# A change to a kernel

A Trainium2 kernel in Tile. Each change is traced through the code before it is run; then its result is given, and at the end why.

## The inputs

From the reference program:

~~~python
kernel_name = 'mk_metaformer_d4_conv_nhwc96_8481a1'
~~~

The reference program's inputs, by name, type and shape:

~~~text
x: float32 [4, 64, 64, 96]
L0_conv_ln_gamma: float32 [96]
L0_conv_ln_beta: float32 [96]
L0_conv_W_in: float32 [96, 4896]
L0_conv_b_in: float32 [4896]
L0_conv_W_out: float32 [96, 96]
L0_conv_b_out: float32 [96]
L0_ffn_W1: float32 [384, 96]
L0_ffn_b1: float32 [384]
L0_ffn_W2: float32 [96, 384]
L0_ffn_b2: float32 [96]
L1_conv_in_proj_w: float32 [384, 96]
L1_conv_conv_w: float32 [192, 1, 3, 3]
L1_conv_conv_b: float32 [192]
L1_conv_x_proj_weight: float32 [4, 38, 192]
L1_conv_dt_projs_weight: float32 [4, 192, 6]
L1_conv_dt_projs_bias: float32 [4, 192]
L1_conv_A_logs: float32 [768, 16]
L1_conv_Ds: float32 [768]
L1_conv_out_norm_w: float32 [192]
L1_conv_out_norm_b: float32 [192]
L1_conv_out_proj_w: float32 [96, 192]
L1_ffn_W1: float32 [384, 96]
L1_ffn_b1: float32 [384]
L1_ffn_W2: float32 [96, 384]
L1_ffn_b2: float32 [96]
L2_conv_in_proj_w: float32 [384, 96]
L2_conv_conv_w: float32 [192, 1, 3, 3]
L2_conv_conv_b: float32 [192]
L2_conv_x_proj_weight: float32 [4, 38, 192]
L2_conv_dt_projs_weight: float32 [4, 192, 6]
L2_conv_dt_projs_bias: float32 [4, 192]
L2_conv_A_logs: float32 [768, 16]
L2_conv_Ds: float32 [768]
L2_conv_out_norm_w: float32 [192]
L2_conv_out_norm_b: float32 [192]
L2_conv_out_proj_w: float32 [96, 192]
L2_ffn_W1: float32 [384, 96]
L2_ffn_b1: float32 [384]
L2_ffn_W2: float32 [96, 384]
L2_ffn_b2: float32 [96]
L3_conv_in_proj_w: float32 [384, 96]
L3_conv_conv_w: float32 [192, 1, 3, 3]
L3_conv_conv_b: float32 [192]
L3_conv_x_proj_w: float32 [4, 38, 192]
L3_conv_dt_w: float32 [4, 192, 6]
L3_conv_dt_b: float32 [4, 192]
L3_conv_A_logs: float32 [768, 16]
L3_conv_Ds: float32 [768]
L3_conv_ln_g: float32 [192]
L3_conv_ln_b: float32 [192]
L3_conv_out_proj_w: float32 [96, 192]
L3_ffn_W1: float32 [384, 96]
L3_ffn_b1: float32 [384]
L3_ffn_W2: float32 [96, 384]
L3_ffn_b2: float32 [96]
~~~

## The kernel

This version passes the check below. Parts that the changes do not touch are left out, as marked.

~~~python
from contextlib import ExitStack
import numpy as np
import concourse.bass as bass
import concourse.tile as tile
from concourse import mybir
from concourse._compat import with_exitstack
from concourse.masks import make_identity
F32 = mybir.dt.float32
F16 = mybir.dt.float16
BF16 = mybir.dt.bfloat16
F8 = mybir.dt.float8e5
AF = mybir.ActivationFunctionType
ALU = mybir.AluOpType
NB = 4
HW = 64
L = HW * HW
C = 96
NS = 16
DI = 192
R = 6
HID = 4 * C
T = 1024
MM = 512
G = MM // 128
NSTRIP = L // MM
SR = MM // HW
NSEG = L // T
PAD = HW + 2
CHUNKS = (((0, 0), (64, 1)), ((64, 0), (0, 1)), ((128, 0), (128, 1)))
NB3 = 96
NC2 = 2 * NS
XPW = NB3 + 2 * R
W_IN = 0
W_OUT = W_IN + 6 * 128
W_CW = W_OUT + 2 * C
W_CB = W_CW + 9 + 6
W_DTB = W_CB + 2
W_AL = W_DTB + 6
W_DS = W_AL + 6 * NS
W_LN = W_DS + 6
W_XP = W_LN + 4
W_SSM = W_XP + 6 * XPW
LG, LQ = C // 32, NS // 4
LT = LG * LQ
L0_GATE = 2 * C
L0_OUT = L0_GATE + C
L0_BIAS = L0_OUT + C
L0_BO = L0_BIAS + 3 * LT + 2 + 3
L0_N = L0_BO + C
F_W2 = HID
F_B1 = F_W2 + 3 * C
F_B2 = F_B1 + 3
F_N = F_B2 + C
class InOrder:
    def __init__(self, tc, engine):
        self.tc, self.engine, self.last = tc, engine, None
    def __getattr__(self, name):
        f = getattr(self.engine, name)
        def call(*a, **k):
            ins = f(*a, **k).ins
            if self.last is not None:
                self.tc.add_manual_dep(
                    ins,
                    self.last,
                    mybir.DependencyInfo(mybir.DependencyClass.NoSync, mybir.DependencyReason.DATA),
                    reason="in order",
                )
            self.last = ins.name
        return call
class Chain:
    def __init__(self, gen, need=False):
        self.gen, self.need, self.done = gen, need, False
@with_exitstack
def metaformer(ctx: ExitStack, tc: tile.TileContext, x, l0_ab, l0_rest, ssm, ffn, out):
    nc = tc.nc
    pe, act, dve, pool, sp = (
        InOrder(tc, e) for e in (nc.tensor, nc.scalar, nc.vector, nc.gpsimd, nc.sync)
    )
    pools = {
        n: ctx.enter_context(tc.tile_pool(name=f"sb{n}", bufs=n)) for n in (1, 2, 3, 4, 5, 6, 13)
    }
    dram = ctx.enter_context(tc.tile_pool(name="dram", bufs=6, space=bass.MemoryType.DRAM))
    pbc = ctx.enter_context(tc.tile_pool(name="pbc", bufs=2, space=bass.MemoryType.PSUM))
    def sb(bufs, tag, shape, dtype=F32):
        return pools[bufs].tile(shape, dtype, tag=tag, name=tag)
    def const(name, shape, dtype=F32):
        return pools[1].tile(shape, dtype, name=name)
    wides = []
    def wide():
        return wides[0].tile([128, T], F32, tag="bc", name="bc")
    banks = {"free": 2, "back": 0, "pool": pbc}
    def bank(name):
        banks["free"] -= 1
        return banks["pool"].tile([128, MM], F32, tag="ps", name=name)
    def release():
        banks["back"] += 1
    def settle():
        banks["free"] += banks["back"]
        banks["back"] = 0
    def exp_and_ln():
        act.preload_act_table_set("natural_log_exp_and_others")
    def pump(chain):
        if chain is None or chain.done:
            return False
        if callable(chain.need):
            if not chain.need():
                return False
        elif chain.need and banks["free"] < 1:
            return False
        try:
            chain.need = next(chain.gen)
        except StopIteration:
            chain.done = True
        return True
    def drain(chain, others=lambda: None, until=lambda: False):
        while chain is not None and not chain.done and not until():
            if not pump(chain):
                others()
            settle()
    exp_and_ln()
    ident = const("ident", [128, 128])
    make_identity(nc, ident)
    twice = const("twice", [128, 128])
# ... lines 124 to 127 left out
    stacked = twice[:, 0:64]
# ... lines 129 to 147 left out
    for layer in range(4):
# ... lines 149 to 159 left out
    class Norm:
        def __init__(self):
            t = sb(13, "norm", [128, 3, G])
            self.v, self.r, self.nm = (t[:, i, :] for i in range(3))
        def measure(self, src, width, e):
            st = sb(5, "st", [128, G, 6])
            mv = sb(5, "mv", [128, G, 2])
# ... lines 167 to 176 left out
        def settle(self):
            act.activation(self.r, self.r, AF.Exp, scale=-0.5)
            yield
            refine(self.r, self.v)
            pool.tensor_tensor(self.nm, self.nm, self.r, ALU.mult)
    def refine(r, v):
        t = sb(5, "t", [128, G])
        pool.tensor_tensor(t, r, r, ALU.mult)
        pool.tensor_tensor(t, t, v, ALU.mult)
        pool.tensor_scalar(t, t, -0.5, 1.5, ALU.mult, ALU.add)
        pool.tensor_tensor(r, r, t, ALU.mult)
    def normalise(dst, src, width, r, nm):
        for g in range(G):
            act.activation(
                dst[:, g, 0:width],
                src[:, g, 0:width],
                AF.Identity,
                bias=nm[:, g : g + 1],
                scale=r[:, g : g + 1],
            )
    def transpose_strip(ps, src, lo, hi):
        for g in range(G):
            pe.transpose(ps[0 : hi - lo, 128 * g : 128 * g + 128], src[:, g, lo:hi], ident)
    def tokens(d, s):
        return d[s * MM : (s + 1) * MM, :].rearrange("(g p) c -> p g c", p=128)
    class Weights:
        def __init__(self, layer):
            self.layer, self.xp = layer, None
            self.w = sb(2, "w", [128, W_XP])
            sp.dma_start(out=self.w, in_=ssm[layer - 1, :, 0:W_XP])
        def derive(self):
            w = self.w
            self.decay = sb(2, "decay", [128, 6 * NS])
            act.activation(self.decay, w[:, W_AL:W_DS], AF.Exp)
            dve.tensor_scalar(self.decay, self.decay, -1.0, None, ALU.mult)
            skip = sb(2, "skip", [128, 3])
            dve.tensor_tensor(skip, w[:, W_DS : W_DS + 3], w[:, W_DS + 3 : W_DS + 6], ALU.add)
            self.skip = sb(2, "skipd", [128, 3, 64])
            for c in range(3):
                dve.tensor_scalar(self.skip[:, c, :], stacked, skip[:, c : c + 1], None, ALU.mult)
        def load_xp(self):
            if self.xp is None:
                self.xp = sb(1, "xp", [128, 6 * XPW])
                sp.dma_start(out=self.xp, in_=ssm[self.layer - 1, :, W_XP:W_SSM])
        def derive_taps(self, some):
            if 0 in some:
                self.lo = sb(1, "tap_lo", [128, 9, 128])
                self.hi = sb(1, "tap_hi", [128, 6, 128])
            for t in some:
                src, dst = (ident, self.lo[:, t, :]) if t < 9 else (twice, self.hi[:, t - 9, :])
                act.activation(dst, src, AF.Copy, scale=self.w[:, W_CW + t : W_CW + t + 1])
    weights = {}
    class Image:
        pass
    def join_orders(im, s, hold):
        yr, yc = hold["in"].pop(s)
        if s + 1 < NSTRIP:
            load_y(im, s + 1, hold)
        cols_a, part_c = hold["cols"]
        yt = sb(2, "yt", [128, G, DI])
        def join(ps, g):
            t0, r0 = 128 * g, SR * s + 2 * g
            o, hi = ps[:, g % 2, 0:128], ps[:, g % 2, 128:DI]
            pe.matmul(o, yr[:, t0 : t0 + 128], ident, start=True, stop=False)
            for r in range(2):
                v = cols_a.rearrange("p (c r) -> p r c", r=HW)[:, r0 + r, :]
                pe.matmul(o[64 * r : 64 * r + 64], v, ident, start=False, stop=True)
            yield
            pe.matmul(hi, yc[:, t0 : t0 + 128], ident[0:64, 0:64], start=True, stop=False)
            for r in range(2):
                for k in range(2):
                    p = slice(64 * k, 64 * k + 64)
                    v = part_c.rearrange("p (c r) -> p r c", r=HW)[p, r0 + r, :]
                    q = 64 * r + 32 * k
                    pe.matmul(
                        hi[q : q + 32], v, ident[p, p], start=False, stop=True, tile_position=(64 * k, q)
                    )
        for pair in range(2):
            ps = bank("y_t")[:, 0 : 2 * DI].rearrange("p (g c) -> p g c", g=2)
            yield from join(ps, 2 * pair)
            yield
            yield from join(ps, 2 * pair + 1)
            yield
            act.copy(yt[:, 2 * pair : 2 * pair + 2, :], ps)
            release()
            yield pair == 0
        yield
# ... lines 264 to 266 left out
    def mixer_out(im, layer, s, hold):
        w = weights[layer].w
        yt, norm = hold.pop(("y", s))
        zl, zh, xr = load_z(im, s)
# ... lines 271 to 293 left out
        ps = bank("out_proj")
# ... lines 295 to 308 left out
    def load_x(im, s):
        xr = sb(2, "xr", [128, G, C])
        sp.dma_start(out=xr, in_=tokens(im.x, s))
        return xr
    def load_y(im, s, hold):
        t = slice(s * MM, (s + 1) * MM)
        yr, yc = sb(3, "pad0", [128, MM]), sb(3, "pad1", [64, MM])
        sp.dma_start(out=yc, in_=im.y[2, 0:64, t])
        sp.dma_start(out=yr[0:64], in_=im.y[0, 0:64, t])
        sp.dma_start(out=yr[64:128], in_=im.y[1, 0:64, t])
        hold["in"][s] = yr, yc
    def load_z(im, s):
        t = slice(s * MM, (s + 1) * MM)
        zl, zh = sb(2, "zl", [128, MM]), sb(2, "zh", [64, MM])
        sp.dma_start(out=zl, in_=im.z[0:128, t])
        sp.dma_start(out=zh, in_=im.z[128:DI, t])
        return zl, zh, load_x(im, s)
    def measure_x(im, s, hold):
        x1 = load_x(im, s)
        yield
        yield
        norm = Norm()
        yield from norm.measure(x1, C, 1e-5)
        hold["x", s] = x1, norm
    def feed_forward(im, layer, s, hold, dst):
        w1, w2, b = ffw[layer]
        x1, norm = hold.pop(("x", s))
# ... lines 336 to 341 left out
        ps = bank("ff_xt")
# ... lines 343 to 367 left out
        ps = bank("ff_y")
# ... lines 369 to 404 left out
        ps = bank("in_xt")
# ... lines 406 to 410 left out
    def project_in(im, layer, s, hold):
        w, xt = weights[layer].w, hold["xt"]
        pads = [sb(3, f"pad{i}", [128, SR + 2, PAD]) for i in range(2)]
        before = hold["pads"].get(s - 1)
        for i, p in enumerate(pads):
# ... lines 416 to 418 left out
            if s == 0:
                pool.memset(p[0:m, 0, :], 0.0)
            if s == NSTRIP - 1:
                pool.memset(p[0:m, SR + 1, :], 0.0)
        hold["pads"][s] = pads
        inner = slice(1, 1 + HW)
        for i, p in enumerate(pads):
            yield True
            ps = bank("in_proj")
            pe.matmul(ps, w[0:C, W_IN + 128 * i : W_IN + 128 * i + 128], xt, start=True, stop=True)
            yield
            v = ps.rearrange("p (h w) -> p h w", w=HW)
            m = 128 if i == 0 else 64
            act.copy(p[0:m, 1 : 1 + SR, inner], v[0:m])
            if i == 1:
                act.copy(p[64:128, 0:SR, inner], v[64:128])
            if before is not None:
                act.copy(before[i][0:m, SR + 1, inner], v[0:m, 0, :])
                act.copy(p[0:m, 0, inner], before[i][0:m, SR, inner])
            release()
        zs = []
        for i, m in ((0, 128), (1, 64)):
            yield True
            o = W_IN + 256 + 128 * i
            ps = bank("z")
            pe.matmul(ps[0:m], w[0:C, o : o + m], xt, start=True, stop=True)
            yield
            z = sb(2, "zl" if i == 0 else "zh", [m, MM])
            act.copy(z, ps[0:m])
            release()
            zs.append(z)
        hold["z"][s] = zs
    def take_in(im, layer, s, hold):
        yield from normalise_in(im, s, hold)
        yield
        yield from project_in(im, layer, s, hold)
    def gate_z(im, s, hold):
        if s < NSTRIP:
            for z in hold["z"][s]:
                act.activation(z, z, AF.Silu)
    def store_z(im, s, hold):
        if s < NSTRIP:
            t = slice(s * MM, (s + 1) * MM)
            for z, a in zip(hold["z"].pop(s), (0, 128)):
                sp.dma_start(out=im.z[a : a + z.shape[0], t], in_=z)
    def convolve(im, layer, s, hold):
        lo, hi = hold["pads"].pop(s)
        taps = weights[layer]
        w = taps.w
        raw = []
        groups = (
            [(taps.lo[:, t, :], lo[:, t // 3 : t // 3 + SR, t % 3 : t % 3 + HW]) for t in range(9)],
            [(taps.hi[:, t, :], hi[:, 0:SR, t : t + HW]) for t in range(3)]
            + [(taps.hi[0:64, 3 + t, :], hi[0:64, 2 : 2 + SR, t : t + HW]) for t in range(3)],
        )
        for i, group in enumerate(groups):
            ps = bank("conv")
            for at, (lhs, rhs) in enumerate(group):
                pe.matmul(ps, lhs, rhs, start=at == 0, stop=at == len(group) - 1)
                yield
            v = sb(1, f"u{i}", [128, MM])
            act.copy(v, ps)
            release()
            yield i == 0
            raw.append(v)
        for i, v in enumerate(raw):
            act.activation(v, v, AF.Silu, bias=w[:, W_CB + i : W_CB + i + 1])
        gate_z(im, s + 1, hold)
        exp_and_ln()
        yield
        yield
        store_z(im, s + 1, hold)
        t = slice(s * MM, (s + 1) * MM)
        cols_a, part_c = hold["cols"]
        sp.dma_start(out=im.u[0, 0:64, t], in_=raw[0][0:64])
        sp.dma_start(out=im.u[1, 0:64, t], in_=raw[0][64:128])
        sp.dma_start(out=im.u[2, 0:64, t], in_=raw[1][0:64])
        for p, src, dst, c0, nc_ in (
            (slice(0, 128), raw[0], cols_a, 0, HW),
            (slice(0, 64), raw[1], part_c, 0, HW // 2),
            (slice(64, 128), raw[1], part_c, HW // 2, HW // 2),
        ):
            pool.tensor_copy(
                dst[p].rearrange("p (c r) -> p r c", r=HW)[:, SR * s : SR * s + SR, :],
                src[p].rearrange("p (r c) -> p r c", c=HW)[:, :, c0 : c0 + nc_],
            )
            if p.start or p.stop == 128:
                yield
        if s == NSTRIP - 1:
            yield
            sp.dma_start(out=im.u[1, 64:128, :], in_=cols_a[0:64])
            sp.dma_start(out=im.u[0, 64:128, :], in_=cols_a[64:128])
            for k in range(2):
                sp.dma_start(
                    out=im.u[2, 64:128, k * L // 2 : (k + 1) * L // 2],
                    in_=part_c[64 * k : 64 * k + 64],
                )
    def between(im, layer, dst=None):
        hold = {"in": {}, "pads": {}, "z": {}}
        new = dram.tile([L, C], F32, tag="x", name="x") if dst is None else dst
        def columns():
            return sb(1, "cols_a", [128, L]), sb(1, "part_c", [128, L // 2])
        def first():
            if layer:
                cols_a, part_c = hold["cols"] = columns()
                sp.dma_start(out=cols_a[0:64], in_=im.y[1, 64:128, :])
                sp.dma_start(out=cols_a[64:128], in_=im.y[0, 64:128, :])
# ... lines 526 to 534 left out
        done = {"y": 0, "x": 0, "end": 0}
        def joins():
            for s in range(NSTRIP):
                yield lambda: done["x"] > s - 2
                yield True
                yield from join_orders(im, s, hold)
                done["y"] += 1
        def mixers():
            for s in range(NSTRIP):
                yield lambda: done["end"] > s - 2 and (layer == 0 or done["y"] > s)
                if layer:
                    yield from mixer_out(im, layer, s, hold)
                else:
                    yield from measure_x(im, s, hold)
                done["x"] += 1
        def feeds():
            for s in range(NSTRIP):
                yield lambda: done["x"] > s
                yield from feed_forward(im, layer, s, hold, new)
                done["end"] += 1
        yield [Chain(f()) for f in (feeds, mixers, joins)[: 3 if layer else 2]]
        if dst is not None:
            return
        def second():
            if layer + 1 not in weights:
                weights[layer + 1] = Weights(layer + 1)
                for _ in range(4):
                    yield
                weights[layer + 1].derive()
                for t in range(0, 15, 3):
                    yield
                    weights[layer + 1].derive_taps(range(t, t + 3))
            im.x = new
            im.u = dram.tile([3, 128, L], F32, tag="u", name="u")
            im.z = dram.tile([DI, L], F32, tag="z", name="z")
            hold["cols"] = columns()
            hold["in"][0] = load_x(im, 0)
            yield
            yield
        yield [Chain(second())]
        done = {"in": 0, "out": 0}
        def takes():
            for s in range(NSTRIP):
                yield lambda: done["out"] > s - 3
                yield from take_in(im, layer + 1, s, hold)
                done["in"] += 1
        def convolves():
            yield lambda: done["in"] > 0
            gate_z(im, 0, hold)
            exp_and_ln()
            yield
            yield
            store_z(im, 0, hold)
            for s in range(NSTRIP):
                yield lambda: done["in"] > min(s + 1, NSTRIP - 1)
                yield True
                yield from convolve(im, layer + 1, s, hold)
                done["out"] += 1
        yield [Chain(f()) for f in (convolves, takes)]
    class Job:
        def __init__(self, rounds, rate=1.4):
            self.rounds, self.rate, self.credit = rounds, rate, 0.0
            self.chains, self.done = [], False
        def step(self):
            self.credit = min(self.credit + self.rate, 3.0)
            while self.credit >= 1 and not self.done:
                self.credit -= 1
                while not self.done and all(c.done for c in self.chains):
                    self.chains = next(self.rounds, None)
                    self.done = self.chains is None
                if self.done:
                    break
                for c in self.chains:
                    pump(c)
        def finish(self):
            while not self.done:
                self.step()
                settle()
    class Item:
        def __init__(self, im, layer, d, seg, chunk):
            self.im, self.layer, self.d, self.seg, self.chunk = im, layer, d, seg, chunk
            self.first, self.last = (seg == 0, seg == NSEG - 1) if d == 0 else (seg == NSEG - 1, seg == 0)
    class Segment:
        pass
    def load_segment(item):
        sg = Segment()
        t = slice(item.seg * T, (item.seg + 1) * T)
        sg.steps = False
        sg.us = [sb(4, "u", [128, T]) for _ in range(3)]
        for c in range(3):
            sp.dma_start(out=sg.us[c], in_=item.im.u[c, :, t])
        weights[item.layer].load_xp()
        sg.bs = sb(2, "bs", [NB3, T], BF16)
        sg.cs = dram.tile([NC2, T], F32, tag="cs", name="cs")
        return sg
    def prepare_segment(item, sg):
        xp = weights[item.layer].xp
        rows = sg.rows = sb(1, "rows", [128, T])
        for k in range(2):
            cols = slice(k * MM, (k + 1) * MM)
            ps = bank("x_proj")
            for c in range(3):
                o = (3 * item.d + c) * XPW
                pe.matmul(
                    ps[0:XPW], xp[:, o : o + XPW], sg.us[c][:, cols], start=c == 0, stop=c == 2
                )
                if c:
                    yield
            bs = sg.bs[:, cols]
            act.copy(rows[0:XPW, cols], ps[0:XPW])
            sg.steps = k == 1
            act.copy(bs[0:32], ps[0:32])
            yield
            rem = rows[64:96, cols]
            dve.tensor_tensor(rem, ps[0:32], bs[0:32], ALU.subtract)
            release()
            yield
            for p in (32, 64):
                act.copy(bs[p : p + 32], rem)
            yield k == 0
        sp.dma_start(out=sg.cs, in_=rows[NC2 : 2 * NC2])
        pool.tensor_tensor(sg.bs[64:96], rows[64:96], sg.bs[64:96], ALU.subtract)
    def prepare_chunk(item):
        w, sg = weights[item.layer].w, item.sg
        i = 3 * item.d + item.chunk
        bias = w[:, W_DTB + i : W_DTB + i + 1]
        f = w[NB3 : NB3 + 2 * R, W_IN + 128 * i : W_IN + 128 * (i + 1)]
        delta, du = sb(2, "delta", [128, T]), sb(2, "du", [128, T])
        for k in range(2):
            cols = slice(k * MM, (k + 1) * MM)
            ps = bank("dt_proj")
            pe.matmul(ps, f, sg.rows[NB3 : NB3 + 2 * R, cols], start=True, stop=True)
            yield
            act.activation(delta[:, cols], ps, AF.Identity, bias=bias)
            release()
            yield k == 0
        act.activation(delta, delta, AF.Softplus)
        exp_and_ln()
        yield
        yield
        pool.tensor_tensor(du, delta, sg.us[item.chunk], ALU.mult)
        item.delta, item.du = delta, du
    def next_segment(items):
        sg = load_segment(items[0])
        for i in items:
            i.sg = sg
        yield
        yield
        yield True
        yield from prepare_segment(items[0], sg)
    def scans(stages, jobs, pac):
        items = [
            Item(im, layer, d, seg if d == 0 else NSEG - 1 - seg, chunk)
            for im, layer in stages
            for d in range(2)
            for seg in range(NSEG)
            for chunk in range(3)
        ]
        at = lambda q: items[q] if 0 <= q < len(items) else None
        sg = load_segment(items[0])
        for i in items[:3]:
            i.sg = sg
        drain(Chain(prepare_segment(items[0], sg), True))
        drain(Chain(prepare_chunk(items[0]), True))
        tiles = [(i, n) for i in items for n in range(NS)]
        last = len(tiles) - 1
        live = {}
        carries = {}
        per = 2 * NSEG * 3
        def start(i):
            if i.first:
                carries[i.chunk] = sb(2, f"carry{i.chunk}", [128, NS])
                pool.memset(carries[i.chunk], 0.0)
            i.carry = carries[i.chunk]
        def c_rows(k):
            i, n = tiles[k]
            c = live[k, "c"] = sb(6, "c", [128, T])
            for half in range(2):
                row = NS * half + n
                sp.dma_start(
                    out=c[64 * half : 64 * half + 64],
                    in_=i.sg.cs[row : row + 1, :].to_broadcast([64, T]),
                )
        def decays(k):
            i, n = tiles[k]
            da = live[k, "da"] = sb(3, "da", [128, T])
            at = (3 * i.d + i.chunk) * NS + n
            act.activation(da, i.delta, AF.Exp, scale=weights[i.layer].decay[:, at : at + 1])
        def b_rows(k):
            i, n = tiles[k]
            b = live[k, "b"] = wide()
            for half in range(2):
                cols = slice(half * MM, (half + 1) * MM)
                pe.matmul(
                    b[:, cols], sel[:, n, :], i.sg.bs[:, cols], start=True, stop=True
                )
        def scan(k, beside):
# ... lines 732 to 735 left out
            h = live[k, "h"] = sb(4, "h", [128, T])
            step = slice(None, None, -1 if i.d else 1)
            dve.tensor_tensor_scan(
                h[:, step],
                da[:, step],
                b[:, step],
                initial=i.carry[:, n : n + 1],
# ... lines 743 to 745 left out
        def carry(k):
            i, n = tiles[k]
            if not i.last:
                end = 0 if i.d else T - 1
                act.copy(i.carry[:, n : n + 1], live[k, "h"][:, end : end + 1])
        def times_c(k):
            i, n = tiles[k]
            c = live[k, "c"]
            pool.tensor_tensor(c, live.pop((k, "h")), c, ALU.mult)
        def add_quarters(i, v, lhs, start, stop):
            for k in range(2):
                for j in range(2):
                    p = slice(64 * j, 64 * j + 64)
                    o = 64 * (j ^ k)
                    pe.matmul(
                        i.acc[o : o + 64, j * MM : (j + 1) * MM],
                        lhs[p],
                        v[p, k * MM : (k + 1) * MM],
                        start=start,
                        stop=stop,
                        tile_position=(64 * j, o),
                    )
        def accumulate(k):
            i, n = tiles[k]
            h = live.pop((k, "c"))
            if n == 0:
                i.acc = pac.tile([128, T], F32, tag="acc", name="acc")
                if i.d == 0:
                    add_quarters(i, i.sg.us[i.chunk], weights[i.layer].skip[:, i.chunk, :], True, False)
                else:
                    add_quarters(i, i.yf, stacked, True, False)
            add_quarters(i, h, stacked, False, n == NS - 1)
        def take(i):
            i.y = sb(2, "y", [128, T])
            act.copy(i.y, i.acc)
        def store(i):
            for j in range(2):
                for k in range(2):
                    o = 64 * (j ^ k)
                    t = i.seg * T + k * MM
                    sp.dma_start(
                        out=i.im.y[i.chunk, 64 * j : 64 * j + 64, t : t + MM],
                        in_=i.y[o : o + 64, j * MM : (j + 1) * MM],
                    )
        chain = segment = None
        start(items[0])
        c_rows(0)
        c_rows(1)
        decays(0)
        decays(1)
        b_rows(0)
        working = []
        def work():
            while working and working[0].done:
                working.pop(0)
            if working:
                working[0].step()
        for k in range(last + 5):
            q, n = divmod(k, NS)
            if k <= last:
                item = items[q]
                nxt = at(q + 1)
                if n == 0:
                    if q % per == 0:
                        item.im.y = dram.tile([3, 128, L], F32, tag="y", name="y")
                        working += jobs[q // per]
                    if item.chunk == 2:
                        drain(segment, work, lambda: nxt.sg.steps)
                    chain = Chain(prepare_chunk(nxt), True) if nxt is not None else None
                if item.chunk == 1 and n == 4 and at(q + 2) is not None:
                    if q % per == per - 2:
                        for job in jobs[q // per][:1]:
                            while not job.done:
                                work()
                                settle()
                    segment = Chain(next_segment(items[q + 2 : q + 5]))
                if n == 8 and nxt is not None:
                    start(nxt)
                if n == 8 and nxt is not None and nxt.d == 1:
                    nxt.yf = sb(2, "y", [128, T])
                    sp.dma_start(out=nxt.yf, in_=nxt.im.y[nxt.chunk, :, nxt.seg * T : (nxt.seg + 1) * T])
            def beside():
                pump(chain)
                pump(segment)
                if n == 13:
                    drain(chain, work)
                    if item.chunk == 2:
                        drain(segment, work)
                work()
            full = items[(k - 4) // NS] if k >= 4 and (k - 4) % NS == NS - 1 else None
            if full is not None:
                take(full)
            if 0 <= k - 1 <= last:
                carry(k - 1)
            if k + 2 <= last:
                c_rows(k + 2)
                decays(k + 2)
            if k + 1 <= last:
                b_rows(k + 1)
            if 0 <= k - 1 <= last:
                times_c(k - 1)
            if k <= last:
                scan(k, beside)
            if full is not None:
                store(full)
            if 0 <= k - 3 <= last:
                accumulate(k - 3)
            settle()
        while working:
            work()
            settle()
    def gated(images, job, pac):
        blocks = [sb(4, "u", [128, T]) for _ in range(4)] + [sb(2, "w", [128, T])]
        for i, v in enumerate(blocks):
            n = min(T, 3 * LT * 128 - i * T)
            sp.dma_start(out=v[0:C, 0:n], in_=l0_ab[:, i * T : i * T + n])
        rest = blocks[-1][:, 3 * LT * 128 - 4 * T : T]
# ... lines 863 to 865 left out
        def block(kind, i):
            b = kind * LT + i
            return blocks[b // 8][0:C, b % 8 * 128 : b % 8 * 128 + 128]
        def col(i):
            return bias[:, i : i + 1]
        b_out = bias[:, L0_BO - L0_BIAS : L0_N - L0_BIAS]
        class Strip:
            pass
        def load(im, s):
            st = Strip()
            st.im, st.s = im, s
            st.xr = sb(2, "x1", [128, G, C])
            sp.dma_start(out=st.xr, in_=tokens(im.src, s))
            return st
        def prepare(st):
            norm, again = Norm(), Norm()
# ... lines 882 to 905 left out
            rows = sb(1, ("rows", "xp")[st.s % 2], [C, 2, MM])
# ... lines 907 to 943 left out
        def finish(st):
            y = sb(6, "c", [C, MM])
            dve.tensor_tensor(y, st.gate, acc[0:C], ALU.mult)
            xr = sb(2, "yt", [128, G, C])
            sp.dma_start(out=xr, in_=tokens(st.im.src, st.s))
            yield
            for g in range(G):
                pool.tensor_tensor(xr[:, g, :], xr[:, g, :], b_out, ALU.add)
            yield True
            ps = bank("l0_out")
            for g in range(G):
                pe.matmul(
                    ps[:, C * g : C * g + C],
                    y[:, 128 * g : 128 * g + 128],
                    rest[0:C, L0_OUT : L0_OUT + C],
                    start=True,
                    stop=True,
                )
            yield
            dve.tensor_tensor(
                xr, xr, ps[:, 0 : G * C].rearrange("p (g c) -> p g c", g=G), ALU.add
            )
            release()
            yield
            sp.dma_start(out=tokens(st.im.x, st.s), in_=xr)
        acc = pac.tile([128, MM], F32, tag="sum", name="sum")
# ... lines 970 to 973 left out
        def project(t):
            st, i = t["st"], t["i"]
            t["ab"] = wide()
            for kind in range(2):
                pe.matmul(
                    t["ab"][:, kind * MM : (kind + 1) * MM], block(kind, i), st.xn, start=True, stop=True
                )
        def recur(t):
            st, i, ab = t["st"], t["i"], t["ab"]
            g = i // LQ
            da = sb(3, "da", [128, T])[:, 0:MM]
            dve.scalar_tensor_tensor(da, ab[:, 0:MM], col(i), st.delta[g], ALU.add, ALU.mult)
            db = ab[:, MM:T]
            dve.scalar_tensor_tensor(db, db, col(LT + i), st.du[g], ALU.add, ALU.mult)
            h = t["h"] = sb(4, "h", [128, T])[:, 0:MM]
            dve.tensor_tensor_scan(
                h, da, db, initial=st.carry[:, i : i + 1], op0=ALU.mult, op1=ALU.add
            )
        def project_c(t):
            t["c"] = pac.tile([128, MM], F32, tag="c", name="c")
            pe.matmul(t["c"], block(2, t["i"]), t["st"].xn, start=True, stop=True)
        def times_c(t):
            st, i, h = t["st"], t["i"], t["h"]
            act.copy(st.carry[:, i : i + 1], h[:, MM - 1 : MM])
            c = sb(6, "c", [128, T])[:, 0:MM]
            act.activation(c, t["c"], AF.Identity, bias=col(2 * LT + i))
            pool.tensor_tensor(c, h, c, ALU.mult)
            t["h"] = c
        def accumulate(three):
            for t in three:
                g, q = divmod(t["i"], LQ)
                pe.matmul(
                    acc[32 * g : 32 * g + 32],
                    fold,
                    t["h"],
                    start=q == 0,
                    stop=q == LQ - 1,
                    tile_position=(0, 32 * g),
                )
        order = [LQ * g + q for q in range(LQ) for g in range(LG)]
        tiles = [(im, s, i) for im, s in strips for i in order]
        made = {}
        current, coming, carry = None, st, None
        def make(k):
# ... lines 1018 to 1021 left out
            if i == 0:
                drain(ahead, help_job)
                current = coming
                if s == 0:
                    carry = sb(2, "l0_carry", [128, LT])
                    pool.memset(carry, 0.0)
                    im.x = dram.tile([L, C], F32, tag="x", name="x")
                current.carry = carry
                ahead = None
                if k // LT + 1 < len(strips):
                    coming = load(*strips[k // LT + 1])
                    ahead = Chain(prepare(coming))
            made[k] = {"st": current, "i": i}
            project(made[k])
        def help_job():
            if job is not None and not job.done:
                job.step()
        make(0)
        for k in range(len(tiles) + 2):
            make(k + 1)
            if k < len(tiles):
                recur(made[k])
            if 0 <= k - 1 < len(tiles):
                project_c(made[k - 1])
                times_c(made[k - 1])
            if k > LG and (k - 2) % LG == LG - 1:
                three = [made.pop(j) for j in range(k - 1 - LG, k - 1)]
                accumulate(three)
                if three[-1]["i"] == LT - 1:
                    drain(ending, help_job)
                    ending = Chain(finish(three[-1]["st"]))
            for c in (ending, ahead, ahead, ahead):
                if c is not None:
                    pump(c)
            if k >= NSTRIP * LT and job is not None:
                job.step()
            settle()
        drain(ending, help_job)
        if job is not None:
            job.finish()
    images = [Image() for _ in range(NB)]
    for i, im in enumerate(images):
        im.src = x[i * L : (i + 1) * L, :]
        im.dst = out[i * L : (i + 1) * L, :]
    with tc.tile_pool(name="pbig", bufs=2, space=bass.MemoryType.PSUM) as wides_pool:
        wides.append(wides_pool)
        with tc.tile_pool(name="pl0", bufs=1, space=bass.MemoryType.PSUM) as pl0:
            gated(images, Job(between(images[0], 0), 2.6), pl0)
        stages = [(im, layer) for layer in range(1, 4) for im in images]
        jobs = []
        for at in range(len(stages)):
            jobs.append([])
            if at + 1 < len(stages):
                im, layer = stages[at + 1]
                jobs[-1].append(Job(between(im, layer - 1), 1.6))
            for im in {10: images[:2], 11: images[2:3]}.get(at, ()):
                jobs[-1].append(Job(between(im, 3, im.dst), 2.6))
        with tc.tile_pool(name="pac", bufs=1, space=bass.MemoryType.PSUM) as pac:
            scans(stages, jobs, pac)
    with tc.tile_pool(name="pend", bufs=6, space=bass.MemoryType.PSUM) as pend:
        banks.update(free=6, back=0, pool=pend)
        Job(between(images[-1], 3, images[-1].dst), 3).finish()
def _layer0(W_in, b_in, W_out, b_out, gamma, beta):
    o = 3 * C
    def tiles(v):
        v = v.reshape(*v.shape[:-2], LG, 32, LQ, 4)
        n = v.ndim
        v = v.transpose(*range(n - 4), n - 4, n - 2, n - 1, n - 3)
        return v.reshape(*v.shape[:-4], LT, 128)
    ab = tiles(W_in[:, o:].reshape(C, 3, C, NS)).reshape(C, 3 * LT * 128)
    rest = np.zeros((128, L0_N), np.float32)
    rest[:C, :L0_GATE] = np.concatenate([W_in[:, i * C : (i + 1) * C] for i in (2, 0)], 1)
    rest[:C, L0_GATE:L0_OUT] = W_in[:, C : 2 * C]
    rest[:C, L0_OUT:L0_BIAS] = W_out
    a = L0_BIAS + 3 * LT
    rest[:, L0_BIAS:a] = tiles(b_in[o:].reshape(3, C, NS)).reshape(3 * LT, 128).T
    rest[:C, a : a + 2] = np.stack([b_in[i * C : (i + 1) * C] for i in (2, 0)], 1)
    a += 2
    rest[:C, a : a + 3] = np.stack([b_in[C : 2 * C], gamma, beta], 1)
    rest[:, L0_BO:L0_N] = b_out
    return np.ascontiguousarray(ab), rest
def _chunks(v):
    v = v.reshape(2, 2, DI, -1)
    v = [np.concatenate([v[:, o, c : c + 64] for c, o in halves], 1) for halves in CHUNKS]
    return np.stack(v, 1).transpose(2, 0, 1, 3)
def _scan(in_w, conv_w, conv_b, xp_w, dt_w, dt_b, A_logs, Ds, ln_w, ln_b, out_w):
    w = np.zeros((128, W_SSM), np.float32)
    twice = np.r_[128:DI, 128:DI]
    xp = np.zeros((128, 2, 3, XPW), np.float32)
    for d in range(2):
        for chunk, halves in enumerate(CHUNKS):
            for k, (ch, order) in enumerate(halves):
                t = xp_w[2 * d + order].T[ch : ch + 64]
                v = xp[64 * k : 64 * k + 64, d, chunk]
                v[:, NS * order : NS * order + NS] = t[:, R : R + NS]
                v[:, NC2 + NS * order : NC2 + NS * order + NS] = t[:, R + NS :]
                v[:, NB3 + R * order : NB3 + R * order + R] = t[:, :R]
    w[:, W_XP:W_SSM] = xp.reshape(128, -1)
    t = in_w.T
    w[:C, W_IN : W_IN + 448] = np.concatenate([t[:, :128], t[:, twice], t[:, DI:]], 1)
    dt = np.zeros((2 * R, 2, 3, 128), np.float32)
    for d in range(2):
        for chunk, halves in enumerate(CHUNKS):
# ... lines 1125 to 1130 left out
    taps = conv_w.reshape(DI, 9)
# ... lines 1132 to 1141 left out
def _ffn(W1, b1, W2, b2):
    w = np.zeros((128, F_N), np.float32)
    w[:C, :HID] = W1.T
    w[:, F_W2:F_B1] = W2.T.reshape(3, 128, C).transpose(1, 0, 2).reshape(128, -1)
    w[:, F_B1:F_B2] = b1.reshape(3, 128).T
    w[:, F_B2:F_N] = b2
    return w
# ... lines 1149 to 1156 left out
def kernel(**inputs):
# ... lines 1158 to 1173 left out
    args = [nc.dram_tensor(n, a.shape, mybir.dt.from_np(a.dtype), kind="ExternalInput").ap() for n, a in arrays.items()]
    args.append(nc.dram_tensor("out_0", (NB * L, C), F32, kind="ExternalOutput").ap())
# ... lines 1176 to 1180 left out
~~~

## The check

Each version is built for the chip and then run in the instruction-level simulator with its race detector on. The run must end, and the outputs must be finite and agree with the reference within bounds. A version can fail by a data race, a semaphore race, a deadlock, NaN or inf, wrong values, a read of memory that it has not written, or a refusal by the build. The simulator fills memory that was never written with NaN and refuses most reads of bytes that still belong to an earlier tile. Tile gives a tile its slot at its first write; tiles of one tag take their slots in the order in which the code first writes them, while other ready work may be reordered; a deadlock over slots is found when the kernel is built. The race detector takes semaphore waits and drains, with what follows from them, as order. Queue order serves between TensorE's matmuls and transposes, except in the row-tile case below; on another engine it does not order a compute instruction's write after an earlier compute instruction's read, whatever the distance. It also counts as data races, when nothing orders them, two engines on one PSUM bank and 32-partition quadrant, reads included; two matmuls from different row tiles of one tiling mode into one bank and quadrant; and two Pool instructions in which different Q7 cores both read or both write the same 16 partitions, the cores being counted from each operand's start partition. A wait on an engine's compute instruction covers its earlier compute instructions. Most reads of SBUF or PSUM bytes last written under another tensor's name are refused, padding included.

## Change 1, to the kernel above

~~~diff
--- before.py
+++ after.py
@@ -51,13 +51,25 @@
 F_B1 = F_W2 + 3 * C
 F_B2 = F_B1 + 3
 F_N = F_B2 + C
+def columns(lhs, rhs, place):
+    n = int(np.prod(rhs.shape[1:])) * (4 if rhs.dtype == F32 else 1)
+    if place is None:
+        return n
+    rows, cols = lhs.shape[0], int(np.prod(lhs.shape[1:]))
+    return n / (max(1, 128 // max(rows, 32)) * max(1, 128 // max(cols, 32)))
+PACE = (2.0, 1600), (2.2, 1800), (2.6, 2000)
 class InOrder:
     def __init__(self, tc, engine):
         self.tc, self.engine, self.last = tc, engine, None
+        self.columns = 0
     def __getattr__(self, name):
         f = getattr(self.engine, name)
         def call(*a, **k):
             ins = f(*a, **k).ins
+            if name == "matmul":
+                self.columns += columns(a[1], a[2], k.get("tile_position"))
+            elif name == "transpose":
+                self.columns += columns(a[1], a[2], None)
             if self.last is not None:
                 self.tc.add_manual_dep(
                     ins,
@@ -220,11 +232,11 @@
                 sp.dma_start(out=self.xp, in_=ssm[self.layer - 1, :, W_XP:W_SSM])
         def derive_taps(self, some):
             if 0 in some:
-                self.lo = sb(1, "tap_lo", [128, 9, 128])
-                self.hi = sb(1, "tap_hi", [128, 6, 128])
+                self.taps = sb(1, "taps", [128, 15, 64])
             for t in some:
-                src, dst = (ident, self.lo[:, t, :]) if t < 9 else (twice, self.hi[:, t - 9, :])
-                act.activation(dst, src, AF.Copy, scale=self.w[:, W_CW + t : W_CW + t + 1])
+                act.activation(
+                    self.taps[:, t, :], stacked, AF.Copy, scale=self.w[:, W_CW + t : W_CW + t + 1]
+                )
     weights = {}
     class Image:
         pass
@@ -463,22 +475,50 @@
                 sp.dma_start(out=im.z[a : a + z.shape[0], t], in_=z)
     def convolve(im, layer, s, hold):
         lo, hi = hold["pads"].pop(s)
-        taps = weights[layer]
-        w = taps.w
+        w, taps = weights[layer].w, weights[layer].taps
         raw = []
-        groups = (
-            [(taps.lo[:, t, :], lo[:, t // 3 : t // 3 + SR, t % 3 : t % 3 + HW]) for t in range(9)],
-            [(taps.hi[:, t, :], hi[:, 0:SR, t : t + HW]) for t in range(3)]
-            + [(taps.hi[0:64, 3 + t, :], hi[0:64, 2 : 2 + SR, t : t + HW]) for t in range(3)],
-        )
-        for i, group in enumerate(groups):
-            ps = bank("conv")
-            for at, (lhs, rhs) in enumerate(group):
-                pe.matmul(ps, lhs, rhs, start=at == 0, stop=at == len(group) - 1)
-                yield
+        half = MM // 2
+        def rows(k, first):
+            return slice(first + SR // 2 * k, first + SR // 2 * (k + 1))
+        def tap_lo(ps, t):
+            for k in range(2):
+                for j in range(2):
+                    p = slice(64 * j, 64 * j + 64)
+                    pe.matmul(
+                        ps[j][64 * k : 64 * k + 64, 0:half],
+                        taps[p, t, :],
+                        lo[p, rows(k, t // 3), t % 3 : t % 3 + HW],
+                        start=t == 0,
+                        stop=t == 8,
+                        tile_position=(64 * j, 64 * k),
+                    )
+        def tap_hi(ps, t):
+            m, first = (128, 0) if t < 3 else (64, 2)
+            for k in range(2):
+                pe.matmul(
+                    ps[0][64 * k : 64 * k + 64, 0:half],
+                    taps[0:m, 9 + t, :],
+                    hi[0:m, rows(k, first), t % 3 : t % 3 + HW],
+                    start=t == 0,
+                    stop=t == 5,
+                    tile_position=(0, 64 * k),
+                )
+        for i, (tap, n) in enumerate(((tap_lo, 9), (tap_hi, 6))):
+            ps = [bank("conv") for _ in range(2 - i)]
+            for t in range(n):
+                tap(ps, t)
+                if t % 2:
+                    yield
+            yield
             v = sb(1, f"u{i}", [128, MM])
-            act.copy(v, ps)
-            release()
+            for j in range(2):
+                for k in range(2):
+                    act.copy(
+                        v[64 * j : 64 * j + 64, half * k : half * (k + 1)],
+                        ps[j if i == 0 else 0][64 * k : 64 * k + 64, 0:half],
+                    )
+            for _ in ps:
+                release()
             yield i == 0
             raw.append(v)
         for i, v in enumerate(raw):
@@ -586,26 +626,41 @@
             yield
             store_z(im, 0, hold)
             for s in range(NSTRIP):
-                yield lambda: done["in"] > min(s + 1, NSTRIP - 1)
-                yield True
+                yield lambda: done["in"] > min(s + 1, NSTRIP - 1) and banks["free"] > 1
                 yield from convolve(im, layer + 1, s, hold)
                 done["out"] += 1
         yield [Chain(f()) for f in (convolves, takes)]
+    load = {"now": 0, "most": 1}
+    def slot():
+        load["now"] = max(0, min(load["now"], 4 * load["most"]) - load["most"])
+    def pumped(chain):
+        before = pe.columns
+        moved = pump(chain)
+        load["now"] += pe.columns - before
+        return moved
     class Job:
-        def __init__(self, rounds, rate=1.4):
-            self.rounds, self.rate, self.credit = rounds, rate, 0.0
+        def __init__(self, rounds, rate, share=0):
+            self.rounds, self.rate, self.share, self.credit = rounds, rate, share, 0.0
             self.chains, self.done = [], False
-        def step(self):
-            self.credit = min(self.credit + self.rate, 3.0)
-            while self.credit >= 1 and not self.done:
+        def step(self, paced=False):
+            if paced:
+                load["most"] = self.share
+            self.credit = min(self.credit + self.rate, 8.0 if paced else 3.0)
+            rounds = 0
+            while self.credit >= 1 and not self.done and rounds < 3:
+                if paced and load["now"] >= load["most"]:
+                    break
                 self.credit -= 1
+                rounds += 1
                 while not self.done and all(c.done for c in self.chains):
                     self.chains = next(self.rounds, None)
                     self.done = self.chains is None
                 if self.done:
                     break
                 for c in self.chains:
-                    pump(c)
+                    if not paced or load["now"] < load["most"]:
+                        pumped(c)
+                self.chains = self.chains[1:] + self.chains[:1]
         def finish(self):
             while not self.done:
                 self.step()
@@ -620,13 +675,19 @@
         sg = Segment()
         t = slice(item.seg * T, (item.seg + 1) * T)
         sg.steps = False
-        sg.us = [sb(4, "u", [128, T]) for _ in range(3)]
-        for c in range(3):
+        sg.us = []
+        def load_u(c):
+            sg.us.append(sb(4, "u", [128, T]))
             sp.dma_start(out=sg.us[c], in_=item.im.u[c, :, t])
+        sg.load_u = load_u
+        load_u(0)
+        load_u(1)
+        return sg
+    def load_rest(item, sg):
+        sg.load_u(2)
         weights[item.layer].load_xp()
         sg.bs = sb(2, "bs", [NB3, T], BF16)
         sg.cs = dram.tile([NC2, T], F32, tag="cs", name="cs")
-        return sg
     def prepare_segment(item, sg):
         xp = weights[item.layer].xp
         rows = sg.rows = sb(1, "rows", [128, T])
@@ -638,8 +699,7 @@
                 pe.matmul(
                     ps[0:XPW], xp[:, o : o + XPW], sg.us[c][:, cols], start=c == 0, stop=c == 2
                 )
-                if c:
-                    yield
+                yield
             bs = sg.bs[:, cols]
             act.copy(rows[0:XPW, cols], ps[0:XPW])
             sg.steps = k == 1
@@ -678,7 +738,9 @@
         sg = load_segment(items[0])
         for i in items:
             i.sg = sg
-        yield
+        for _ in range(4):
+            yield
+        load_rest(items[0], sg)
         yield
         yield True
         yield from prepare_segment(items[0], sg)
@@ -692,6 +754,7 @@
         ]
         at = lambda q: items[q] if 0 <= q < len(items) else None
         sg = load_segment(items[0])
+        load_rest(items[0], sg)
         for i in items[:3]:
             i.sg = sg
         drain(Chain(prepare_segment(items[0], sg), True))
@@ -795,11 +858,11 @@
         decays(1)
         b_rows(0)
         working = []
-        def work():
+        def work(paced=False):
             while working and working[0].done:
                 working.pop(0)
             if working:
-                working[0].step()
+                working[0].step(paced)
         for k in range(last + 5):
             q, n = divmod(k, NS)
             if k <= last:
@@ -809,14 +872,16 @@
                     if q % per == 0:
                         item.im.y = dram.tile([3, 128, L], F32, tag="y", name="y")
                         working += jobs[q // per]
+                    chain = None
+                if n == 4 and nxt is not None:
                     if item.chunk == 2:
                         drain(segment, work, lambda: nxt.sg.steps)
-                    chain = Chain(prepare_chunk(nxt), True) if nxt is not None else None
-                if item.chunk == 1 and n == 4 and at(q + 2) is not None:
+                    chain = Chain(prepare_chunk(nxt), True)
+                if item.chunk == 1 and n == 2 and at(q + 2) is not None:
                     if q % per == per - 2:
                         for job in jobs[q // per][:1]:
                             while not job.done:
-                                work()
+                                job.step()
                                 settle()
                     segment = Chain(next_segment(items[q + 2 : q + 5]))
                 if n == 8 and nxt is not None:
@@ -825,13 +890,14 @@
                     nxt.yf = sb(2, "y", [128, T])
                     sp.dma_start(out=nxt.yf, in_=nxt.im.y[nxt.chunk, :, nxt.seg * T : (nxt.seg + 1) * T])
             def beside():
-                pump(chain)
-                pump(segment)
+                slot()
+                pumped(chain)
+                pumped(segment)
                 if n == 13:
                     drain(chain, work)
                     if item.chunk == 2:
                         drain(segment, work)
-                work()
+                work(True)
             full = items[(k - 4) // NS] if k >= 4 and (k - 4) % NS == NS - 1 else None
             if full is not None:
                 take(full)
@@ -1073,9 +1139,9 @@
             jobs.append([])
             if at + 1 < len(stages):
                 im, layer = stages[at + 1]
-                jobs[-1].append(Job(between(im, layer - 1), 1.6))
+                jobs[-1].append(Job(between(im, layer - 1), *PACE[layer > 1]))
             for im in {10: images[:2], 11: images[2:3]}.get(at, ()):
-                jobs[-1].append(Job(between(im, 3, im.dst), 2.6))
+                jobs[-1].append(Job(between(im, 3, im.dst), *PACE[2]))
         with tc.tile_pool(name="pac", bufs=1, space=bass.MemoryType.PSUM) as pac:
             scans(stages, jobs, pac)
     with tc.tile_pool(name="pend", bufs=6, space=bass.MemoryType.PSUM) as pend:
~~~

### Trace

1. The hunks, in order.
- `columns`, `PACE`, `InOrder.columns`: Python counters; no instruction.
- `derive_taps`: tags `tap_lo`, `tap_hi` replaced by `taps` [128, 15, 64] in `sb1`, made from `stacked`.
- `convolve`: tiled matmuls; group 0 holds two "ps" banks, group 1 one; four `act.copy` per group into `u0`, `u1`.
- `convolves`: needs `banks["free"] > 1`.
- `slot`, `pumped`, `Job.step`: pacing by PE columns, rotation of `self.chains`.
- `load_segment`, `load_rest`: the third `u` tile, `xp`, `bs`, `cs` come later.
- `prepare_segment`: one more yield while holding `x_proj`.
- `next_segment`, `scans`: `load_rest` after four yields; `prepare_chunk` starts at n == 4, the segment at n == 2; `job.step()` in the forced finish.
- `beside` and the job rates.

2. Counters. Every printed `pe.matmul` and `pe.transpose` has three positional arguments, so `a[1]`, `a[2]` exist. Calls in `mixer_out`, `feed_forward`, `normalise_in` and `prepare` are left out. `gated` has its own local `load`, which does not reach the dict that `pumped` closes over. `Job(..., 2.6)` and `Job(..., 3)` supply `rate`. `PACE[layer > 1]` indexes 0 or 1.

3. `taps`. `derive_taps(range(0, 3))` creates the tile; calls for t = 0..14 write all 15 planes, all 128 partitions. Space falls from 15 × 128 × 4 = 7680 to 3840 bytes. The lines filling `twice` are left out; its use as `stacked` in `add_quarters` with `lhs[p]` for both halves makes it a 64×64 identity on each half. One slot, as the old tags had; the write for layer+1 comes in `second`, after the rounds of earlier jobs.

4. `tap_lo` values. For j = 1, `taps[64:128, t, :]` is diag(w[64:128, W_CW+t]), the lower block of the old diagonal. SR = 8, so `rows(k, first)` is first..first+4 and first+4..first+8. With t = 8: first = 2, rows 2..6 and 6..10 of a 10-row pad, columns 2..66 of PAD = 66. In range. 4 × 64 = 256 = `half` columns. `ps[j][64k : 64k+64]` holds channels 64j.., tokens 256k..; the copy puts it at `v[64j.., 256k..]`. That matches the old layout.

5. PSUM in `tap_lo`. Do two row tiles share a bank? Row tile j writes only `ps[j]`, and two live tiles are two banks. Within `ps[j]` the groups k = 0, 1 sit on quadrants 0-1 and 2-3. The Trainium skill's page "PSUM — Partial Sum Buffer" states that a starting matmul clears bits only on the quadrants it writes, so `start=t == 0` for k = 1 leaves k = 0 intact. A bank reused by a later tile waits on the release after the ScalarE copies, which waited on the matmuls.

6. `tap_hi`. t = 0..2 use 128 rows, t = 3..5 use rows 0:64, both at row 0, into `ps[0]`. The passing code already followed 128-row matmuls with `taps.hi[0:64, ...]` in one bank; here the column tile is 64. The row position is 0 in both, and the row sizes differ, so these are not two row tiles of one tiling mode; queue order serves. Index `9 + t` reaches 14; `t % 3` gives the old column shifts. Rows for t = 5, k = 1: 6..10 on partitions 0:64, written by `project_in` or the memset. Rows 0..8 on 64:128 come from `p[64:128, 0:SR, inner]`. The copies duplicate `ps[0]` into both halves of `v`, as `twice` did. Copies with j ≠ k shift partitions by 64; `act.copy(bs[p : p + 32], rem)` is a shifted ScalarE copy already, and starts 0 and 64 are quadrant starts. Only columns 0:256 are read, all written.

7. Bank count. `pump` tests the lambda and runs to the first yield in one call, so both banks are taken with free = 2. Both are released before `yield i == 0`, which asks for one free bank. `between(images[-1], 3, dst)` returns before convolves. Can the two-bank need block for ever? In `drain(chain, work)` a waiting chain holds no bank and `work` steps unpaced. In the forced finish at q % per == 22, n == 2, `chain` is None (the last one drained at n == 13) and the previous segment was drained at n == 13 of chunk 2, so no outsider holds a bank. `takes` stops at `done["out"] > s - 3`, so banks fall free and `convolves` starts. The lambda closes over s, evaluated while the generator is suspended at that s.

8. Pacing. `slot()` lowers `load["now"]` by `most` each tile; a skipped chain only waits. At "most" = 1 before the first paced step, the clamp leaves 3. Data order between chains rests on the `done` counters, which are unchanged. Does rotation alter the `Silu` and `exp_and_ln` pairs? They lie within one pump. With pads at bufs 3: `takes` strip s needs out ≥ s−2, so strips s−2.. s are live at most, three slots, unchanged.

9. Tag `u`, four slots. Segment A holds A0, A1, A2; one slot is free. At chunk 1, n == 2, B0 takes the free slot and B1 needs A0's. For d == 0 the last reader of A0 is `accumulate` of chunk 0, n = 0, emitted at loop n = 3 of chunk 0; earlier. For B2 the slot is A1's: for d == 0 its last readers are `du` (drained in chunk 0) and `accumulate(k - 3)` at chunk 1, n = 3. Pumps: n = 2 loads and first yield, n = 3, 4, 5 the other yields, n = 6 `load_rest`. A1's reader is emitted at n = 3, before. The old code loaded at n = 4, also after.

10. Segment timeline. n = 6 yields, n = 7 yields True, n = 8 on takes `x_proj`; `sg.us[2]`, `bs`, `cs`, `xp` exist by then. `rows` has one slot: its last reader for A is `prepare_chunk` of chunk 2, now started at chunk 1, n = 4. B's `rows` is first written by `act.copy(rows[0:XPW, cols], ...)` after three matmul yields, at n = 11 at the earliest. Has the chain read A's `rows` by then? The chain needs a bank for each of its two matmuls: n = 4 matmul k = 0, n = 5 release, n = 6 matmul k = 1, when banks are free. In the old code it began at n = 0, with the write at about n = 9.

11. The delayed case. `chain` is pumped first each tile, but `work(True)` runs up to three rounds after it, with `settle()` only at the tile's end. After `settle`, the chain has first claim on any free bank; the segment gets one only if a bank remains after the chain's pump. At the chain's second request (need True) and free ≥ 1 the chain takes it. So the segment can take `x_proj` at n ≥ 8 only when the chain is not waiting for a bank, or has just taken one. Worst case: chain takes k = 0 at n = 8, segment the other bank at n = 8; n = 9 chain releases; n = 10 `pumped(chain)` precedes the job, takes the settled bank, emits the k = 1 matmul; n = 11 the copy into `rows`. If the chain then waits on ScalarE, its activation at n = 11 precedes the copy, as `pumped(chain)` comes first. The reader is emitted before the new writer, so no slot cycle.

12. `xp`, one slot: the new layer's load at n = 6 follows all readers in segment A's preparation, drained in the previous chunk 2. `delta`, `du` have two slots: the new pair replaces item q−1's, whose last `decays` and scan are emitted earlier; `scan` is partly left out. `decays(k + 2)` first reads `nxt.delta` at n = 14, after the drain at n == 13. `c_rows` and `b_rows` of the next segment follow the segment drain at n == 13. The forced finish precedes `load_segment`, so `im.u` is written.

13. Weighing. No fault was followed to a failure. The riskiest new access is the paired row tiles in `tap_lo`, closed by `ps[j]`; next is the single `rows` slot, closed by `pumped(chain)` before `pumped(segment)`. Remaining exposure is a slot deadlock from the new interleaving through left-out lines. A pass is forecast.

Verdict before the run: it passes the check (chance of passing: 70 in 100).

### Result

The version passed the check. It also gave the right result on a Trainium2 chip.

## Why change 1 passed

A near version failed with a data race:

~~~text
PsumBankConflict: PSUM bank conflict (core 0): PE WRITE(conv_6151) and the earlier PE WRITE(conv_6151) both use PSUM bank 1, partitions 64-95, and nothing orders them: the earlier instruction is PE instruction #1341 and engine PE is only synchronized with PE instructions through #1335. PSUM collision: two Tensor Engine matmuls from different row tiles (stationary operands at SBUF partitions 64 and 0, tiling mode 64x64) write the same PSUM bank quadrant (partitions 64-127 and 64-127) without ordering. The PE array runs different row tiles of one tiling mode concurrently; on trn2 this is NRT error 1004 (PSUM_COLLISION) at 4 or more fp32 columns per matmul and silently wrong sums at 1-2 columns [cut]
~~~

From that version to this one (the hunks that bear on the fault; 2 others are left out):

~~~diff
--- before.py
+++ after.py
@@ -484,12 +484,12 @@
             for k in range(2):
                 for j in range(2):
-                    p, o = slice(64 * j, 64 * j + 64), 64 * (j ^ k)
+                    p = slice(64 * j, 64 * j + 64)
                     pe.matmul(
-                        ps[o : o + 64, half * k : half * (k + 1)],
+                        ps[j][64 * k : 64 * k + 64, 0:half],
                         taps[p, t, :],
                         lo[p, rows(k, t // 3), t % 3 : t % 3 + HW],
                         start=t == 0,
                         stop=t == 8,
-                        tile_position=(64 * j, o),
+                        tile_position=(64 * j, 64 * k),
                     )
         def tap_hi(ps, t):
@@ -505,5 +505,5 @@
                 )
         for i, (tap, n) in enumerate(((tap_lo, 9), (tap_hi, 6))):
-            ps = bank("conv")
+            ps = [bank("conv") for _ in range(2 - i)]
             for t in range(n):
                 tap(ps, t)
@@ -631,6 +627,5 @@
             store_z(im, 0, hold)
             for s in range(NSTRIP):
-                yield lambda: done["in"] > min(s + 1, NSTRIP - 1)
-                yield True
+                yield lambda: done["in"] > min(s + 1, NSTRIP - 1) and banks["free"] > 1
                 yield from convolve(im, layer + 1, s, hold)
                 done["out"] += 1
~~~

The risk lay in `tap_lo`, which issues 64x64 matmuls from row tiles 0 and 64 back to back. The message and the Trainium skill's page "PSUM — Partial Sum Buffer" state the same rule: two matmuls from different row tiles of one tiling mode must not write one bank and quadrant unordered. Disjoint columns do not help.

The near version put all four matmuls into one `bank("conv")` at `o = 64 * (j ^ k)`. Partitions 64-127 then took (k=0, j=1) from row tile 64 and (k=1, j=0) from row tile 0. These two adjacent matmuls are likely the pair around #1341. At 256 columns per matmul the message gives error 1004 on a chip (not run).

This version writes `ps[j][64 * k : 64 * k + 64, 0:half]`, with `ps = [bank("conv") for _ in range(2 - i)]`. Each row tile owns a bank, and k selects quadrants 0-1 or 2-3, so `start=t == 0` for one group leaves the other's bits alone. `banks["free"] > 1` starts a strip only when both banks are free.

`add_quarters` uses the same `j ^ k` safely. Its columns `j * MM : (j + 1) * MM` of the `[128, T]` fp32 `acc` give each row tile its own 2 KiB bank.

The trace in hindsight. Step 5 decided it: "Row tile j writes only `ps[j]`" is the line that the near version lacked. Step 7 closed the two-bank demand. Given one `beside` call per tile (the call is in the left-out lines of `scan`), the timings in steps 9 to 11 recount correctly (`load_rest` at n = 6, `x_proj` at n = 8, the `rows` copy at n = 11).

Step 3 inferred the contents of `twice` from its use, since those lines are left out. Steps 2 and 12 named left-out bodies. Step 6 inferred that 128-row and 64-row matmuls from row 0 may share a bank. The simulator and chip runs settle these points, and the successful build settles step 13's slot deadlock.

To carry over. When a matmul is split into tiles with different row positions in `tile_position`, list the bank and quadrants of each output and confirm that no two row tiles of one tiling mode share both with nothing ordering them. An index pattern such as `j ^ k` copied from a two-bank tile into a one-bank tile loses that separation.
